# A change to a kernel

A Trainium2 kernel in Tile for eight cores. Each change is traced through the code before it is run; then its result is given, and at the end why.

## The inputs

From the reference program:

~~~python
kernel_name = 'mk_seq_preln_d1_jaxref_r4_31269d'
~~~

The reference program's inputs, by name, type and shape, before any split over the cores:

~~~text
L0_attn_hidden_states: bfloat16 [1, 2048, 1024]
L0_attn_wq: bfloat16 [1024, 1024]
L0_attn_bq: bfloat16 [1024]
L0_attn_wk: bfloat16 [1024, 1024]
L0_attn_bk: bfloat16 [1024]
L0_attn_wv: bfloat16 [1024, 1024]
L0_attn_bv: bfloat16 [1024]
L0_attn_wl: bfloat16 [1024, 1024]
L0_attn_bl: bfloat16 [1024]
L0_ffn_w1: bfloat16 [2752, 1024]
L0_ffn_w2: bfloat16 [2752, 1024]
L0_ffn_w3: bfloat16 [1024, 2752]
~~~

## The kernel

This version passes the check below.

~~~python
from contextlib import ExitStack
from concourse import bass, mybir
from concourse.masks import make_identity
F32 = mybir.dt.float32
BF16 = mybir.dt.bfloat16
FP16 = mybir.dt.float16
I16 = mybir.dt.int16
ALU = mybir.AluOpType
ACT = mybir.ActivationFunctionType
AX = mybir.AxisListType
AXES = ("core_a", "core_b", "hbm")
GROUPS = [list(range(8))]
NF4 = [-1.0, -0.6961928009986877, -0.5250730514526367, -0.39491748809814453, -0.28444138169288635,
       -0.18477343022823334, -0.09105003625154495, 0.0, 0.07958029955625534, 0.16093020141124725,
       0.24611230194568634, 0.33791524171829224, 0.44070982933044434, 0.5626170039176941,
       0.7229568362236023, 1.0]
QS = 32767.0
ACT_STEPS = [14, 0, 13, 1]
DVE_STEPS = [7, 6, 8, 5, 9, 4, 10, 3, 11, 2, 12]
W12 = [(0, 6), (6, 11), (11, 16), (16, 22)]
W3 = [(0, 0, 11), (1, 0, 7), (1, 7, 11)]
NY = 2
BATCHES = [[7, 14, 6, 8, 0, 5, 9, 4], [13, 10, 3, 1, 11, 2, 12]]
NMAX = 1536
def fp16(v):
    import struct
    return struct.unpack("e", struct.pack("e", v))[0]
def input_shard_spec():
    return {
        "L0_attn_hidden_states": (None, AXES, None),
        "L0_attn_wq": (None, AXES),
        "L0_attn_wk": (None, AXES),
        "L0_attn_wv": (None, AXES),
        "L0_ffn_w1": (None, AXES),
        "L0_ffn_w2": (None, AXES),
    }
def kernel(tc, ins, outs):
    nc = tc.nc
    x_in = ins["L0_attn_hidden_states"][0]
    wqkv = [ins["L0_attn_wq"], ins["L0_attn_wk"], ins["L0_attn_wv"]]
    bqkv = [ins["L0_attn_bq"], ins["L0_attn_bk"], ins["L0_attn_bv"]]
    w1, w2, w3 = ins["L0_ffn_w1"], ins["L0_ffn_w2"], ins["L0_ffn_w3"]
    out = outs[0]
    pid = nc.sync.partition_id()
    es = ExitStack()
    ET = mybir.EngineType
    with es:
        es.enter_context(tc.manual_schedule(engines={ET.PE, ET.Activation, ET.DVE, ET.Pool}))
        big = es.enter_context(tc.sbuf_pool(name="big", bufs=1, reuse_waits="tile"))
        const = es.enter_context(tc.sbuf_pool(name="const", bufs=1))
        qp = es.enter_context(tc.sbuf_pool(name="quant", bufs=1))
        psA = es.enter_context(tc.psum_pool(name="psA", bufs=1))
        psM = es.enter_context(tc.psum_pool(name="psM", bufs=2))
        psT = es.enter_context(tc.psum_pool(name="psT", bufs=2))
        XB = 49152
        nblk = [(t1 - t0) * 2 - (1 if t1 == 22 else 0) for t0, t1 in W12] + [j1 - j0 for _, j0, j1 in W3]
        NW = len(W12)
        NCH = len(nblk)
        wqkvT = big.tile([128, 8, 3072], BF16, name="wqkvT", offset=0)
        w12T = [None] * len(W12)
        off = XB
        for c in range(NY):
            w12T[c] = big.tile([128, 8, nblk[c] * 128], BF16, name=f"w12T{c}", offset=off)
            off += 2048 * nblk[c]
        keep = es.enter_context(tc.sbuf_pool(name="keep", bufs=1))
        apool_es = ExitStack()
        ap = apool_es.enter_context(tc.sbuf_pool(name="attn", bufs=1))
        x = ap.tile([128, 2, 1024], BF16, name="x")
        wraw = ap.tile([128, 3, 1024], BF16, name="wraw", tag="U")
        def load_w(i, eng=nc.sync):
            eng.dma_start(out=wraw[:, i, :].rearrange("p (t c) -> p t c", c=128),
                              in_=wqkv[i].rearrange("(t p) c -> p t c", p=128))
        ident = const.tile([128, 128], BF16, name="ident")
        make_identity(nc, ident[:])
        load_w(0)
        load_w(1)
        nc.sync.dma_start(out=x[:, 0, :], in_=x_in[0:128, :])
        raws = {}
        def load(c, eng):
            if c < NW:
                t0, t1 = W12[c]
                raw = qp.tile([128, NMAX], BF16, name=f"raw{c}", tag="raw", bufs=2)
                full = min(t1, 21)
                dst = raw[:, 0:(full - t0) * 256].rearrange("p (t s c) -> p t s c", s=2, c=128)
                for s, w in enumerate((w1, w2)):
                    eng.dma_start(out=dst[:, :, s, :], in_=w[t0 * 128:full * 128, :].rearrange("(t p) c -> p t c", p=128))
                    if t1 == 22:
                        eng.dma_start(out=raw[64 * s:64 * s + 64, (21 - t0) * 256:(21 - t0) * 256 + 128],
                                      in_=w[2688:2752, :])
            else:
                b, j0, j1 = W3[c - NW]
                raw = qp.tile([128, NMAX], BF16, name=f"raw{c}", tag="raw", bufs=2)
                if j1 == 11:
                    nc.vector.memset(raw[64:128, (11 - j0) * 128 - 64:(11 - j0) * 128], 0.0)
                rows = w3[bass.ds(pid * 64 + b * 512, 64), :]
                for a in range(2):
                    e = min(a * 1408 + j1 * 128, 2752)
                    s = a * 1408 + j0 * 128
                    nc.sync.dma_start(out=raw[64 * a:64 * a + 64, 0:e - s], in_=rows[:, s:e])
            raws[c] = raw
        load(0, nc.sync)
        nc.sync.dma_start(out=x[:, 1, :], in_=x_in[128:256, :])
        biasp = ap.tile([128, 3072], BF16, name="biasp")
        nc.vector.memset(biasp[:], 0.0)
        ones = const.tile([128, 128], BF16, name="ones")
        nc.vector.memset(ones[:], 1.0)
        neghalf = const.tile([128, 1], F32, name="neghalf")
        nc.gpsimd.memset(neghalf[:], -0.5)
        nbias = const.tile([128, len(ACT_STEPS)], F32, name="nbias")
        id32 = const.tile([128, 32], BF16, name="id32")
        step_w = const.tile([128, 15, 32], FP16, name="step_w")
        weight = {}
        for ks in (range(7, 15), range(6, -1, -1)):
            have = 0.0
            for k in ks:
                want = NF4[k + 1] if k >= 7 else -NF4[k]
                d = 2.0 * fp16((want - have) * 0.5)
                have += d
                weight[k] = d
        offset = 0.0
        for j, k in enumerate(ACT_STEPS):
            offset += (0.5 if k >= 7 else -0.5) * weight[k]
            nc.gpsimd.memset(nbias[:, j:j + 1], -(NF4[k] + NF4[k + 1]) * 0.5 * QS)
        def step_consts():
            for j in range(4):
                nc.vector.tensor_copy(id32[32 * j:32 * j + 32, :], ident[32 * j:32 * j + 32, 32 * j:32 * j + 32])
            for k in range(15):
                w = weight[k] * 0.5 if k in ACT_STEPS else (weight[k] if k >= 7 else -weight[k])
                nc.vector.tensor_scalar(step_w[:, k, :], id32[:], w, None, op0=ALU.mult)
        def transpose_cols(src, n, dst):
            g = 0
            while g < n:
                w = min(1024, n - g)
                pt = psT.tile([128, 1024], BF16, name="pt", tag="pt")
                for b in range(0, w, 128):
                    nc.tensor.transpose(pt[:, b:b + 128], src[:, g + b:g + b + 128], ident[:])
                nc.scalar.copy(dst[:, g:g + w], pt[:, 0:w])
                g += w
        def ln_T(src, T):
            st = ap.tile([128, 2, 6], F32, name="st", tag="st", bufs=2)
            for h in range(2):
                nc.vector.bn_stats(st[:, h, :], src[:, h * 512:(h + 1) * 512])
            mv = ap.tile([128, 2], F32, name="mv", tag="mv", bufs=2)
            nc.vector.bn_aggr(mv[:], st[:])
            rs = ap.tile([128, 1], F32, name="rs", tag="rs", bufs=2)
            nc.vector.tensor_scalar(rs[:], mv[:, 1:2], 1e-5, None, op0=ALU.add)
            nc.gpsimd.tensor_tensor(rs[:], rs[:], neghalf[:], op=ALU.pow)
            xn = ap.tile([128, 1024], BF16, name="xn", tag="xn", bufs=2)
            nc.vector.tensor_scalar(xn[:], src, mv[:, 0:1], rs[:], op0=ALU.subtract, op1=ALU.mult)
            pt = psT.tile([128, 1024], BF16, name="pt", tag="pt")
            for k in range(8):
                nc.tensor.transpose(pt[:, k * 128:(k + 1) * 128], xn[:, k * 128:(k + 1) * 128], ident[:])
            return pt
        xT = ap.tile([128, 8, 256], BF16, name="xT")
        xTv = ap.tile([128, 8, 256], BF16, name="xTv")
        col1 = ExitStack()
        cc = col1.enter_context(tc.collective(replica_groups=GROUPS, sems=3 + NY,
                                              shared_outs=[wqkvT[:]] + [w12T[c][:] for c in range(NY)]))
        def send(cc, sem, dst, src):
            inc = cc.remote_dma_broadcast_einops(dst, src, remote_sem=sem, repeat="R p f -> S p R f")
            cc.wait_inc(sem, inc, acquire=[dst])
        def share_qkv(i):
            wst = ap.tile([128, 1024], BF16, name=f"wst{i}", tag=f"wst{i}")
            transpose_cols(wraw[:, i, :], 1024, wst)
            send(cc, cc.sems[i], wqkvT[:, :, i * 1024:(i + 1) * 1024], wst[:])
        share_qkv(0)
        load_w(2, nc.scalar)
        load(1, nc.scalar)
        for i in range(3):
            nc.scalar.dma_start(out=biasp[0:1, i * 1024:(i + 1) * 1024], in_=bqkv[i][:].unsqueeze(0))
        pts = []
        for T in range(2):
            if T == 0:
                share_qkv(1)
            pt = ln_T(x[:, T, :], T)
            nc.scalar.copy(xT[:, :, T * 128:(T + 1) * 128], pt[:].rearrange("p (k t) -> p k t", k=8))
            nc.scalar.copy(
                xTv[:, :, T * 128:(T + 1) * 128].rearrange("p k (c n) -> p k c n", c=4),
                pt[:].rearrange("p (k n c) -> p k c n", k=8, c=4))
        share_qkv(2)
        step_consts()
        GATE = [0]
        qx = [None]
        hook = [lambda ready: None]
        clock = {"dve": 0.0, "pe": 0.0}
        arrive = {}
        w3T = [None] * len(W3)
        def dve(us, after_pe=False):
            if after_pe:
                clock["dve"] = max(clock["dve"], clock["pe"] + 0.2)
            clock["dve"] += us
        def pe(us, ready=0.0):
            clock["pe"] = max(clock["pe"], ready) + us
        def quant_stream():
            colls = [col1]
            cur = [cc, 3]
            def next_block(shared, sems):
                colls[0].close()
                colls[0] = ExitStack()
                cur[0] = colls[0].enter_context(tc.collective(replica_groups=GROUPS, sems=sems,
                                                              shared_outs=[t[:] for t in shared]))
                cur[1] = 0
            def wrap_up(c, tail):
                nb = nblk[c]
                dve(0.1 + 4 * ((nb + 3) // 4) * 128 / 960, after_pe=True)
                res, parts = finish(c, *tail)
                yield True
                hook[0](clock["dve"] + 0.2)
                stg = transposed(c, res, parts)
                yield from share(c, stg)
            def parts_of(c):
                nb = nblk[c]
                L = (nb + 3) // 4
                full = nb - 3 * L
                return ([(128, 0, full)] if full else []) + ([(96, full, L)] if full < L else [])
            def spread_absmax(c, A, am16):
                nb = nblk[c]
                L = (nb + 3) // 4
                for j in range(4):
                    for g in range(4):
                        m = 2 * min(L, nb - g * L)
                        if m > 0:
                            nc.tensor.matmul(A[32 * g:32 * g + 32, j, 384:384 + m], id32[32 * j:32 * j + 32, :],
                                             am16[32 * j:32 * j + 32, 2 * g * L:2 * g * L + m],
                                             start=True, stop=True, tile_position=(32 * j, 32 * g))
                ams = qp.tile([128, 24], F32, name="ams", tag="ams", bufs=2)
                views = []
                for np_, y0, y1 in parts_of(c):
                    v = ams[0:np_, 8 * y0:8 * y1].rearrange("p (j b) -> p j b", j=4)
                    nc.scalar.copy(v, A[0:np_, :, 384 + 2 * y0:384 + 2 * y1])
                    views.append(v)
                return views
            def finish(c, A, ams):
                res = qp.tile([128, 4, 384], BF16, name="res", tag="res", bufs=1)
                for (np_, y0, y1), v in zip(parts_of(c), ams):
                    nc.vector.scalar_tensor_tensor(
                        res[0:np_, :, y0 * 128:y1 * 128].rearrange("p j (b e) -> p j b e", e=64),
                        A[0:np_, :, y0 * 128:y1 * 128].rearrange("p j (b e) -> p j b e", e=64), offset,
                        v.unsqueeze(3).to_broadcast([np_, 4, 2 * (y1 - y0), 64]),
                        op0=ALU.add, op1=ALU.mult)
                return res, parts_of(c)
            def transposed(c, res, parts):
                nb = nblk[c]
                L = (nb + 3) // 4
                stg = qp.tile([128, NMAX], BF16, name="stg", tag="stg", bufs=2)
                for np_, y0, y1 in parts:
                    ng = np_ // 32
                    for y in range(y0, y1):
                        pt = psT.tile([128, 4, 128], BF16, name="pt", tag="pt")
                        for j in range(4):
                            nc.tensor.transpose(pt[:, j, 0:np_], res[0:np_, j, y * 128:y * 128 + 128],
                                                ident[0:np_, 0:np_])
                        sv = stg[:, 0:4 * L * 128].rearrange("p (g y j r) -> p y g j r", g=4, j=4, r=32)
                        nc.scalar.copy(sv[:, y, 0:ng], pt[:, :, 0:np_].rearrange("p j (g r) -> p g j r", r=32))
                        pe(0.3)
                return stg
            def share(c, stg):
                n = nblk[c] * 128
                if c == NY:
                    while GATE[0] < 2:
                        yield False
                    o = 0
                    for k in range(NY, NW):
                        w12T[k] = big.tile([128, 8, nblk[k] * 128], BF16, name=f"w12T{k}", offset=o)
                        o += 2048 * nblk[k]
                    next_block(w12T[NY:NW], NW - NY)
                if c == NW:
                    while GATE[0] < 3:
                        yield False
                    o = XB
                    for k in range(len(W3)):
                        w3T[k] = big.tile([128, 8, nblk[NW + k] * 128], BF16, name=f"w3T{k}", offset=o)
                        o += 2048 * nblk[NW + k]
                    next_block(w3T, len(W3))
                dst = w12T[c] if c < NW else w3T[c - NW]
                send(cur[0], cur[0].sems[cur[1]], dst[:], stg[:, 0:n])
                cur[1] += 1
                arrive[c] = max(clock["dve"], clock["pe"]) + 3.0 + n * 0.0057
                if c == NCH - 1:
                    colls[0].close()
            def prepare(c):
                nb = nblk[c]
                n = nb * 128
                raw = raws.pop(c)
                rv = raw[:, 0:n].rearrange("p (b e) -> p b e", e=64)
                am = qp.tile([128, NMAX // 64], BF16, name="am", tag="am", bufs=2)
                z = qp.tile([128, NMAX // 64], F32, name="z", tag="z", bufs=2)
                r = qp.tile([128, NMAX // 64], F32, name="r", tag="r", bufs=2)
                b = 2 * nb
                nc.vector.tensor_reduce(am[:, 0:b], rv, axis=AX.X, op=ALU.max, apply_absolute_value=True)
                nc.vector.tensor_scalar(z[:, 0:b], am[:, 0:b], 0.0, None, op0=ALU.is_equal)
                nc.vector.tensor_tensor(z[:, 0:b], z[:, 0:b], am[:, 0:b], op=ALU.add)
                nc.vector.reciprocal(r[:, 0:b], z[:, 0:b])
                dve(n / 960 + 0.6)
                yield True
                q = qp.tile([128, NMAX], I16, name="q", tag="q", bufs=1)
                nc.vector.scalar_tensor_tensor(
                    q[:, 0:n].rearrange("p (b e) -> p b e", e=64), rv, QS,
                    r[:, 0:b].unsqueeze(2).to_broadcast([128, b, 64]), op0=ALU.mult, op1=ALU.mult)
                dve(n / 960 + 0.1)
                if c + 2 < NCH:
                    load(c + 2, nc.sync)
                return q, am
            tail = None
            pe_end = 0.0
            for c in range(NCH):
                q, am = yield from prepare(c)
                if tail is not None:
                    yield from wrap_up(c - 1, tail)
                    tail = None
                yield True
                if c == 1:
                    while GATE[0] < 1:
                        yield False
                nb = nblk[c]
                n = nb * 128
                L = (nb + 3) // 4
                A = psA.tile([128, 4, 512], F32, name="acc", tag="A")
                ams = spread_absmax(c, A, am)
                done = 0
                nd = na = 0
                clock["dve"] = max(clock["dve"], pe_end)
                for batch in BATCHES:
                    masks = []
                    for k in batch:
                        b = (NF4[k] + NF4[k + 1]) * 0.5 * QS
                        if k in ACT_STEPS:
                            pool, tag, bufs = (qp, "sg", 3) if na < 3 or c < 2 else (qx[0], "sgx", 1)
                            m = pool.tile([128, NMAX], FP16, name="sg", tag=tag, bufs=bufs)
                            j = ACT_STEPS.index(k)
                            nc.scalar.activation(m[:, 0:n], q[:, 0:n], ACT.Sign, bias=nbias[:, j:j + 1], scale=1.0)
                            na += 1
                        else:
                            pool, tag, bufs = (qp, "m", 6) if nd < 6 or c < 2 else (qx[0], "mx", 5)
                            m = pool.tile([128, NMAX], FP16, name="m", tag=tag, bufs=bufs)
                            nc.vector.tensor_scalar(m[:, 0:n], q[:, 0:n], b, None,
                                                    op0=ALU.is_gt if k >= 7 else ALU.is_le)
                            dve(n / 3840 + 0.07)
                            nd += 1
                        masks.append((k, m))
                    yield True
                    hook[0](clock["dve"] + 0.4)
                    for kk, mm in masks:
                        for j in range(4):
                            for g in range(4):
                                w = 128 * min(L, nb - g * L)
                                if w > 0:
                                    nc.tensor.matmul(A[32 * g:32 * g + 32, j, 0:w],
                                                     step_w[32 * j:32 * j + 32, kk, :],
                                                     mm[32 * j:32 * j + 32, g * L * 128:g * L * 128 + w],
                                                     start=(done == 0), stop=(done == 14),
                                                     tile_position=(32 * j, 32 * g))
                        done += 1
                    pe(0.2 + len(masks) * (0.02 + L * 0.06), clock["dve"] + 0.4)
                    yield True
                pe_end = clock["pe"]
                tail = (A, ams)
                if c == 0:
                    yield from wrap_up(0, tail)
                    tail = None
            yield from wrap_up(NCH - 1, tail)
        stream = quant_stream()
        over = [False]
        def step():
            try:
                return next(stream)
            except StopIteration:
                over[0] = True
                return False
        def pump(us):
            t = clock["dve"] + us
            while not over[0] and clock["dve"] < t:
                if not step():
                    return
        x1 = keep.tile([128, 2, 1024], F32, name="x1")
        x2T = keep.tile([128, 8, 256], BF16, name="x2T")
        def proj(T, i):
            y = ap.tile([128, 1024], BF16, name=f"qkv{T}{i}", tag=f"wst{i}" if T else f"qkv{i}")
            for h in range(2):
                pm = psM.tile([128, 512], F32, name="pm", tag="pm")
                o = i * 1024 + h * 512
                for k in range(8):
                    lhs = (xTv if i == 2 else xT)[:, k, T * 128:(T + 1) * 128]
                    nc.tensor.matmul(pm[:], lhs, wqkvT[:, k, o:o + 512], start=(k == 0), stop=False)
                nc.tensor.matmul(pm[:], ones[:], biasp[:, o:o + 512], start=False, stop=True)
                nc.scalar.copy(y[:, h * 512:(h + 1) * 512], pm[:])
            return y
        def to_heads(i, y):
            if i < 2:
                t = ap.tile([128, 32, 32], BF16, name=f"hd{i}", tag=f"hd{i}", bufs=2 - i)
                nc.vector.transpose(t[:].rearrange("p i h -> p h i"), y[:].rearrange("p (h d) -> p h d", d=32))
            else:
                t = ap.tile([128, 32, 33], BF16, name="vT", tag="vT")
                nc.gpsimd.memset(t[:, :, 32:33], 1.0)
                nc.vector.transpose(t[:, :, 0:32].rearrange("p n d -> p d n"), y[:].rearrange("p (t d) -> p d t", d=32))
            return t
        def scores(qT, kT):
            S = psA.tile([128, 4, 512], F32, name="S", tag="A")
            for i in range(32):
                c, i4 = i % 4, i // 4
                for j in range(4):
                    nc.tensor.matmul(S[32 * c:32 * c + 32, j, i4 * 32:i4 * 32 + 32],
                                     qT[32 * j:32 * j + 32, i, :], kT[32 * j:32 * j + 32, i, :],
                                     start=True, stop=True, tile_position=(32 * j, 32 * c))
            return S
        def softmax(S):
            Sv = S[:, :, 0:256].rearrange("p j (i t) -> p j i t", t=32)
            mx = ap.tile([128, 4, 8], F32, name="mx", tag="mx")
            nc.vector.tensor_reduce(mx[:], Sv, axis=AX.X, op=ALU.max)
            sp = ap.tile([128, 3072], BF16, name="sp", tag="U")
            sd = sp[:, 0:2048].bitcast(F32)
            P = sp[:, 2048:3072]
            nc.vector.tensor_tensor(sd.rearrange("p (j i t) -> p j i t", j=4, t=32), Sv,
                                    mx[:].unsqueeze(3).to_broadcast([128, 4, 8, 32]), op=ALU.subtract)
            nc.scalar.activation(P, sd, ACT.Exp, scale=32.0 ** -0.5)
            return P
        def context(PT, vT):
            O = psA.tile([128, 4, 512], F32, name="O", tag="A")
            for i4 in range(8):
                for j in range(4):
                    n = 8 * j + i4
                    for c in range(4):
                        nc.tensor.matmul(O[32 * j:32 * j + 32, c, i4 * 33:i4 * 33 + 33],
                                         PT[32 * c:32 * c + 32, n, :], vT[32 * c:32 * c + 32, n, :],
                                         start=True, stop=True, tile_position=(32 * c, 32 * j))
            return O
        def normalize(O):
            Ov = O[:, :, 0:264].rearrange("p c (i e) -> p c i e", e=33)
            rz = ap.tile([128, 4, 8], F32, name="rz", tag="rz")
            nc.vector.reciprocal(rz[:], Ov[:, :, :, 32])
            ctx = ap.tile([128, 32, 32], BF16, name="ctx", tag="ctx")
            nc.vector.tensor_tensor(ctx[:].rearrange("p (i c) d -> p c i d", c=4), Ov[:, :, :, 0:32],
                                    rz[:].unsqueeze(3).to_broadcast([128, 4, 8, 32]), op=ALU.mult)
            return ctx
        def x1T(T, ctx):
            ctxT = ap.tile([128, 1024], BF16, name="ctxT", tag="ctxT")
            nc.vector.transpose(ctxT[:].rearrange("p (h d) -> p d h", d=32), ctx[:].rearrange("p m d -> p d m"))
            nc.vector.tensor_tensor(x1[:, T, :], x[:, T, :], ctxT[:], op=ALU.add)
        def transposeP(P):
            PT = ap.tile([128, 32, 32], BF16, name="PT", tag="PT")
            nc.vector.transpose(PT[:].rearrange("p a b -> p (a b)"), P)
            return PT
        def steps(k):
            for _ in range(k):
                step()
        steps(2)
        q0 = proj(0, 0)
        steps(3)
        qT = to_heads(0, q0)
        q1 = proj(1, 0)
        steps(2)
        k0 = proj(0, 1)
        qT1 = to_heads(0, q1)
        while 0 not in arrive:
            step()
        kT = to_heads(1, k0)
        v0 = proj(0, 2)
        S0 = scores(qT, kT)
        k1 = proj(1, 1)
        P0 = softmax(S0)
        steps(1)
        PT = transposeP(P0)
        vT = to_heads(2, v0)
        v1 = proj(1, 2)
        O0 = context(PT, vT)
        kT = to_heads(1, k1)
        ctx0 = normalize(O0)
        S1 = scores(qT1, kT)
        x1T(0, ctx0)
        P1 = softmax(S1)
        ln2a = ln_T(x1[:, 0, :], 0)
        nc.scalar.copy(x2T[:, :, 0:128], ln2a[:].rearrange("p (k t) -> p k t", k=8))
        PT = transposeP(P1)
        vT = to_heads(2, v1)
        O1 = context(PT, vT)
        steps(1)
        ctx1 = normalize(O1)
        GATE[0] = 1
        x1T(1, ctx1)
        ln2b = ln_T(x1[:, 1, :], 1)
        nc.scalar.copy(x2T[:, :, 128:256], ln2b[:].rearrange("p (k t) -> p k t", k=8))
        steps(2)
        GATE[0] = 2
        apool_es.close()
        ap2 = es.enter_context(tc.sbuf_pool(name="ffn", bufs=1, reuse_waits="tile"))
        hT = ap2.tile([128, 22, 256], BF16, name="hT")
        qx[0] = ap2
        clock["dve"] = clock["pe"] = 0.0
        for c in arrive:
            arrive[c] = 0.0
        pend = []
        def mults():
            m, t, sl, gu, ready = pend.pop(0)
            clock["dve"] = max(clock["dve"], ready)
            nc.vector.tensor_tensor(hT[0:m, t, :], sl[0:m], gu[0:m, 1, :], op=ALU.mult)
            dve(0.35)
        def due():
            while pend and pend[0][4] <= clock["dve"]:
                mults()
        def fill_until(ready):
            while not over[0] and not (ready() and clock["pe"] <= clock["dve"] + 1.5):
                if not step():
                    break
                due()
        def ffn1_tile(c, t):
            t0, t1 = W12[c]
            m = 128 if t < 21 else 64
            o = (t - t0) * 256
            if len(pend) >= 2:
                mults()
            gu = psM.tile([128, 2, 256], F32, name="gu", tag="pm")
            for s in range(2):
                for k in range(8):
                    nc.tensor.matmul(gu[0:m, s, :], w12T[c][:, k, o + s * m:o + s * m + m], x2T[:, k, :],
                                     start=(k == 0), stop=(k == 7))
            pe(2.15, arrive[c])
            sl = ap2.tile([128, 256], F32, name="sl", tag="sl", bufs=3)
            nc.scalar.activation(sl[0:m], gu[0:m, 0, :], ACT.Silu)
            pend.append((m, t, sl, gu, clock["pe"] + 0.8))
        tiles = [(c, t) for c in range(NW) for t in range(*W12[c])]
        def arrived(c, slack=0.5):
            return c in arrive and arrive[c] <= max(clock["dve"], clock["pe"]) + slack
        def next_tile():
            c, t = tiles.pop(0)
            ffn1_tile(c, t)
            due()
            if not any(c < NY for c, _ in tiles):
                GATE[0] = 3
        def filler(ready):
            while tiles and clock["pe"] + 0.5 < ready and arrived(tiles[0][0], 0.0):
                next_tile()
        hook[0] = filler
        while tiles:
            fill_until(lambda: not tiles or arrived(tiles[0][0]))
            if tiles:
                next_tile()
        while pend:
            mults()
        ys = {}
        ysb = ap2.tile([128, 2, 2, 512], BF16, name="ysb")
        def ffn2(k, Ts=(0, 1)):
            b, j0, j1 = W3[k]
            if j0 == 0:
                ys[b] = [psM.tile([128, 512], F32, name=f"y{b}{T}", tag="pm") for T in range(2)]
            for j in range(j0, j1):
                fill_until(lambda: arrived(NW + k))
                for a in range(2):
                    t = 11 * a + j
                    m = 128 if t < 21 else 64
                    for T in Ts:
                        nc.tensor.matmul(
                            ys[b][T][:], hT[0:m, t, T * 128:(T + 1) * 128],
                            w3T[k][0:m, :, (j - j0) * 128 + a * 64:(j - j0) * 128 + a * 64 + 64],
                            start=(j == 0 and a == 0), stop=(j == 10 and a == 1))
                pe(0.54 * len(Ts), arrive[NW + k])
        def add_residual(b, T):
            nc.vector.tensor_tensor(ysb[:, b, T, :], x1[:, T, b * 512:(b + 1) * 512], ys[b][T][:], op=ALU.add)
        ffn2(0)
        for T in range(2):
            add_residual(0, T)
        ffn2(1)
        while not over[0]:
            step()
        every = [big.tile([128, 8, 512], BF16, name=f"every{i}", offset=8192 * i) for i in range(4)]
        with tc.collective(replica_groups=GROUPS, sems=4, shared_outs=[e[:] for e in every]) as cc2:
            for b in range(2):
                for T in range(2):
                    i = 2 * b + T
                    if b == 1:
                        ffn2(2, (T,))
                        add_residual(1, T)
                    send(cc2, cc2.sems[i], every[i][:], ysb[:, b, T, :])
                    ov = out[0].rearrange("(r T p) (b e) -> b T p r e", r=8, T=2, b=2)[b, T]
                    for h in range(2):
                        eng = nc.sync if h == 0 else nc.scalar
                        eng.dma_start(out=ov[:, 4 * h:4 * h + 4], in_=every[i][:, 4 * h:4 * h + 4])
~~~

## The check

Each version is built for the chip and then run in the instruction-level simulator with its race detector on. The run must end, and the outputs must be finite and agree with the reference within bounds. A version can fail by a data race, a semaphore race, a deadlock, NaN or inf, wrong values, a read of memory that it has not written, or a refusal by the build. The simulator fills memory that was never written with NaN and refuses most reads of bytes that still belong to an earlier tile. Tile gives a tile its slot at its first write; tiles of one tag take their slots in the order in which the code first writes them, while other ready work may be reordered; a deadlock over slots is found when the kernel is built.

## Change 1, to the kernel above

~~~diff
--- before.py
+++ after.py
@@ -98,7 +98,6 @@
                     s = a * 1408 + j0 * 128
                     nc.sync.dma_start(out=raw[64 * a:64 * a + 64, 0:e - s], in_=rows[:, s:e])
             raws[c] = raw
-        load(0, nc.sync)
         nc.sync.dma_start(out=x[:, 1, :], in_=x_in[128:256, :])
         biasp = ap.tile([128, 3072], BF16, name="biasp")
         nc.vector.memset(biasp[:], 0.0)
@@ -136,7 +135,7 @@
                     nc.tensor.transpose(pt[:, b:b + 128], src[:, g + b:g + b + 128], ident[:])
                 nc.scalar.copy(dst[:, g:g + w], pt[:, 0:w])
                 g += w
-        def ln_T(src, T):
+        def layernorm(src):
             st = ap.tile([128, 2, 6], F32, name="st", tag="st", bufs=2)
             for h in range(2):
                 nc.vector.bn_stats(st[:, h, :], src[:, h * 512:(h + 1) * 512])
@@ -147,6 +146,8 @@
             nc.gpsimd.tensor_tensor(rs[:], rs[:], neghalf[:], op=ALU.pow)
             xn = ap.tile([128, 1024], BF16, name="xn", tag="xn", bufs=2)
             nc.vector.tensor_scalar(xn[:], src, mv[:, 0:1], rs[:], op0=ALU.subtract, op1=ALU.mult)
+            return xn
+        def tokT(xn):
             pt = psT.tile([128, 1024], BF16, name="pt", tag="pt")
             for k in range(8):
                 nc.tensor.transpose(pt[:, k * 128:(k + 1) * 128], xn[:, k * 128:(k + 1) * 128], ident[:])
@@ -163,21 +164,28 @@
             wst = ap.tile([128, 1024], BF16, name=f"wst{i}", tag=f"wst{i}")
             transpose_cols(wraw[:, i, :], 1024, wst)
             send(cc, cc.sems[i], wqkvT[:, :, i * 1024:(i + 1) * 1024], wst[:])
+        def put_xT(T, xn):
+            pt = tokT(xn)
+            nc.scalar.copy(xT[:, :, T * 128:(T + 1) * 128], pt[:].rearrange("p (k t) -> p k t", k=8))
+            return pt
+        def put_xTv(T, pt):
+            nc.scalar.copy(
+                xTv[:, :, T * 128:(T + 1) * 128].rearrange("p k (c n) -> p k c n", c=4),
+                pt[:].rearrange("p (k n c) -> p k c n", k=8, c=4))
         share_qkv(0)
+        xn0 = layernorm(x[:, 0, :])
+        share_qkv(1)
+        load(0, nc.scalar)
         load_w(2, nc.scalar)
+        pt0 = put_xT(0, xn0)
+        xn1 = layernorm(x[:, 1, :])
+        pt1 = put_xT(1, xn1)
+        share_qkv(2)
+        put_xTv(0, pt0)
+        put_xTv(1, pt1)
         load(1, nc.scalar)
         for i in range(3):
             nc.scalar.dma_start(out=biasp[0:1, i * 1024:(i + 1) * 1024], in_=bqkv[i][:].unsqueeze(0))
-        pts = []
-        for T in range(2):
-            if T == 0:
-                share_qkv(1)
-            pt = ln_T(x[:, T, :], T)
-            nc.scalar.copy(xT[:, :, T * 128:(T + 1) * 128], pt[:].rearrange("p (k t) -> p k t", k=8))
-            nc.scalar.copy(
-                xTv[:, :, T * 128:(T + 1) * 128].rearrange("p k (c n) -> p k c n", c=4),
-                pt[:].rearrange("p (k n c) -> p k c n", k=8, c=4))
-        share_qkv(2)
         step_consts()
         GATE = [0]
         qx = [None]
@@ -235,7 +243,7 @@
                 for (np_, y0, y1), v in zip(parts_of(c), ams):
                     nc.vector.scalar_tensor_tensor(
                         res[0:np_, :, y0 * 128:y1 * 128].rearrange("p j (b e) -> p j b e", e=64),
-                        A[0:np_, :, y0 * 128:y1 * 128].rearrange("p j (b e) -> p j b e", e=64), offset,
+                        A[0:np_, :, y0 * 128:y1 * 128].rearrange("p j (b e) -> p j b e", e=64), offset if c else 0.0,
                         v.unsqueeze(3).to_broadcast([np_, 4, 2 * (y1 - y0), 64]),
                         op0=ALU.add, op1=ALU.mult)
                 return res, parts_of(c)
@@ -293,7 +301,8 @@
                 nc.vector.reciprocal(r[:, 0:b], z[:, 0:b])
                 dve(n / 960 + 0.6)
                 yield True
-                q = qp.tile([128, NMAX], I16, name="q", tag="q", bufs=1)
+                pool, tag = (qp, "q") if c < 2 or c % 2 else (qx[0], "qx")
+                q = pool.tile([128, NMAX], I16, name="q", tag=tag, bufs=1)
                 nc.vector.scalar_tensor_tensor(
                     q[:, 0:n].rearrange("p (b e) -> p b e", e=64), rv, QS,
                     r[:, 0:b].unsqueeze(2).to_broadcast([128, b, 64]), op0=ALU.mult, op1=ALU.mult)
@@ -309,14 +318,9 @@
                     yield from wrap_up(c - 1, tail)
                     tail = None
                 yield True
-                if c == 1:
-                    while GATE[0] < 1:
-                        yield False
                 nb = nblk[c]
                 n = nb * 128
                 L = (nb + 3) // 4
-                A = psA.tile([128, 4, 512], F32, name="acc", tag="A")
-                ams = spread_absmax(c, A, am)
                 done = 0
                 nd = na = 0
                 clock["dve"] = max(clock["dve"], pe_end)
@@ -324,7 +328,12 @@
                     masks = []
                     for k in batch:
                         b = (NF4[k] + NF4[k + 1]) * 0.5 * QS
-                        if k in ACT_STEPS:
+                        if k in ACT_STEPS and c == 0:
+                            m = qp.tile([128, NMAX], FP16, name="sg", tag="sg", bufs=3)
+                            nc.vector.tensor_scalar(m[:, 0:n], q[:, 0:n], b, 2.0 if k >= 7 else -2.0,
+                                                    op0=ALU.is_gt if k >= 7 else ALU.is_le, op1=ALU.mult)
+                            dve(n / 3840 + 0.07)
+                        elif k in ACT_STEPS:
                             pool, tag, bufs = (qp, "sg", 3) if na < 3 or c < 2 else (qx[0], "sgx", 1)
                             m = pool.tile([128, NMAX], FP16, name="sg", tag=tag, bufs=bufs)
                             j = ACT_STEPS.index(k)
@@ -339,6 +348,11 @@
                             nd += 1
                         masks.append((k, m))
                     yield True
+                    if done == 0:
+                        while c == 1 and GATE[0] < 1:
+                            yield False
+                        A = psA.tile([128, 4, 512], F32, name="acc", tag="A")
+                        ams = spread_absmax(c, A, am)
                     hook[0](clock["dve"] + 0.4)
                     for kk, mm in masks:
                         for j in range(4):
@@ -374,9 +388,10 @@
                     return
         x1 = keep.tile([128, 2, 1024], F32, name="x1")
         x2T = keep.tile([128, 8, 256], BF16, name="x2T")
-        def proj(T, i):
-            y = ap.tile([128, 1024], BF16, name=f"qkv{T}{i}", tag=f"wst{i}" if T else f"qkv{i}")
-            for h in range(2):
+        def proj(T, i, halves=(0, 1), y=None):
+            if y is None:
+                y = ap.tile([128, 1024], BF16, name=f"qkv{T}{i}", tag=f"wst{i}" if T else f"qkv{i}")
+            for h in halves:
                 pm = psM.tile([128, 512], F32, name="pm", tag="pm")
                 o = i * 1024 + h * 512
                 for k in range(8):
@@ -443,43 +458,47 @@
         def steps(k):
             for _ in range(k):
                 step()
+        q0 = proj(0, 0)
         steps(2)
-        q0 = proj(0, 0)
-        steps(3)
         qT = to_heads(0, q0)
+        steps(1)
         q1 = proj(1, 0)
         steps(2)
         k0 = proj(0, 1)
         qT1 = to_heads(0, q1)
+        steps(1)
+        kT = to_heads(1, k0)
+        steps(1)
+        S0 = scores(qT, kT)
+        v0 = proj(0, 2)
         while 0 not in arrive:
             step()
-        kT = to_heads(1, k0)
-        v0 = proj(0, 2)
-        S0 = scores(qT, kT)
         k1 = proj(1, 1)
         P0 = softmax(S0)
         steps(1)
         PT = transposeP(P0)
         vT = to_heads(2, v0)
-        v1 = proj(1, 2)
         O0 = context(PT, vT)
+        v1 = proj(1, 2, (0,))
+        ctx0 = normalize(O0)
         kT = to_heads(1, k1)
-        ctx0 = normalize(O0)
         S1 = scores(qT1, kT)
+        proj(1, 2, (1,), v1)
         x1T(0, ctx0)
         P1 = softmax(S1)
-        ln2a = ln_T(x1[:, 0, :], 0)
-        nc.scalar.copy(x2T[:, :, 0:128], ln2a[:].rearrange("p (k t) -> p k t", k=8))
+        xn0 = layernorm(x1[:, 0, :])
         PT = transposeP(P1)
         vT = to_heads(2, v1)
         O1 = context(PT, vT)
+        pt0 = tokT(xn0)
+        nc.scalar.copy(x2T[:, :, 0:128], pt0[:].rearrange("p (k t) -> p k t", k=8))
         steps(1)
         ctx1 = normalize(O1)
         GATE[0] = 1
         x1T(1, ctx1)
-        ln2b = ln_T(x1[:, 1, :], 1)
-        nc.scalar.copy(x2T[:, :, 128:256], ln2b[:].rearrange("p (k t) -> p k t", k=8))
-        steps(2)
+        xn1 = layernorm(x1[:, 1, :])
+        pt1 = tokT(xn1)
+        nc.scalar.copy(x2T[:, :, 128:256], pt1[:].rearrange("p (k t) -> p k t", k=8))
         GATE[0] = 2
         apool_es.close()
         ap2 = es.enter_context(tc.sbuf_pool(name="ffn", bufs=1, reuse_waits="tile"))
~~~

### Trace

**Step 1. Hunks in order.**
- `load(0, nc.sync)` is removed from the sync queue. It returns as `load(0, nc.scalar)` after `share_qkv(1)` (tag `raw`, 2 slots).
- `ln_T` is split into `layernorm` (tags `st`, `mv`, `rs`, `xn`) and `tokT` (PSUM tag `pt` in `psT`, 2 slots).
- `put_xT` and `put_xTv` split the two ACT copies out of each `pt`. The order is now share 0, layernorm 0, share 1, loads, `put_xT` 0, layernorm 1, `put_xT` 1, share 2, `put_xTv` 0, `put_xTv` 1.
- `finish` adds 0.0 instead of `offset` for chunk 0.
- `q` takes tag `qx` in `qx[0]` for even c from 2 up.
- The gate and the allocation of `A` move behind the first batch's masks.
- Chunk 0 makes its Sign steps on DVE.
- `proj` gains `halves` and `y`.
- The attention order and the `steps` counts change, and the last `steps(2)` is removed.

**Step 2. Loads.** Raw slots are first written as raw0, then raw1, both from the scalar queue. `load(2)` follows in `prepare(0)` after the read of raw0. For chunk 0, t1 is 6, so `full` is 6 and the load is 1536 columns, equal to `NMAX`. `load_w(2, nc.scalar)` still precedes `share_qkv(2)`, which reads `wraw[:, 2, :]`. The `biasp` rows are still loaded before any `proj`. Nothing is left unwritten here.

**Step 3. Do two `pt` slots carry the new order?** The pool is `psT`, `bufs=2`. It cannot hide a third slot: `psA` takes [128, 4, 512] F32, four banks; `psM` two; `psT` two; eight in all. `transpose_cols` with n = 1024 makes one `pt` per share. First writes in code order:
- share 0: slot a, freed by its `nc.scalar.copy(dst...)`.
- share 1: slot b, freed the same way.
- `pt0` from `tokT(xn0)`: slot a. Read by the `xT` copy and later by `put_xTv(0, pt0)`.
- `pt1` from `tokT(xn1)`: slot b. Read by the `xT` copy and later by `put_xTv(1, pt1)`.
- share 2: needs a or b.

A tile's release depends on all of its accessors. `pt0` is therefore not released by the `xT` copy; its last reader is `nc.scalar.copy(xTv[...], pt[...])`, written after `share_qkv(2)`. The same holds for `pt1`. Both slots are held when share 2's first transpose wants one.

**Step 4. Can the late readers run first?** They need only `pt0` and `pt1`, which are already written, so their data are ready. The question is the order on ACT. The kernel enters `tc.manual_schedule(engines={ET.PE, ET.Activation, ET.DVE, ET.Pool})`, which names Activation and PE. Read plainly, the order of these engines is the order in the code. The ACT order is then:
1. `xT` copy of `pt0`
2. `xT` copy of `pt1`
3. `nc.scalar.copy(dst[:, g:g + w], pt[:, 0:w])` of share 2
4. `xTv` copy of `pt0`
5. `xTv` copy of `pt1`

Item 3 waits for share 2's PE transposes. Those wait for a `pt` slot. The slot waits for item 4 or 5. Items 4 and 5 stand behind item 3 on ACT, whose queue the Trainium skill's PSUM page calls strict FIFO. The cycle closes within one engine pair. Before the change, each `pt` had both copies written right after its transposes and before the next `pt`, so this cycle did not exist. If the scheduler could hoist items 4 and 5, the cycle would open; the printed line naming Activation speaks against that.

**Step 5. Chunk 0 arithmetic.** For k ≥ 7, half weight times 2·is_gt gives w·gt, and Sign plus the offset share 0.5w gives the same. For k < 7, half weight times −2·is_le gives −w·le, which equals 0.5w·Sign − 0.5w. With these steps the offset must be 0, and it is. The values agree. Tag `sg` keeps 3 slots; batch one uses two (14, 0), batch two reuses one after the matmuls of batch one, which are already written.

**Step 6. Generator steps against `qx[0]` and tag `A`.** Yields for chunk 0:
- 1: after the reciprocal
- 2: after `q`
- 3: masks of batch one
- 4: `A` and its matmuls
- 5: masks of batch two
- 6: its matmuls
- 7: `finish`

The calls are `steps(2)`, `steps(1)`, `steps(2)`, `steps(1)`, `steps(1)`, reaching yield 7 before `scores(qT, kT)`. `finish`, the last reader of chunk 0's `A`, is thus written before `S0` takes tag `A`.

The `while 0 not in arrive` loop runs step 8, which shares chunk 0 and stops in `prepare(1)`. The next `steps(1)` makes `q` of chunk 1, and the last one makes its first 8 masks: `m` 6 slots, `sg` 2. Chunk 1's `A` is requested only in the next step, after `GATE[0] = 2` and after `O1` has been read. `prepare(2)` comes later still, so `qx[0]` is already `ap2`.

**Step 7. Attention order.** `S0`, `O0`, `S1`, `O1` each have their readers (`softmax`, `normalize`) written before the next tile of tag `A`. `kT` on tag `hd1`, one slot, is rewritten after `scores(qT, kT)`. `v1` gets both halves before `to_heads(2, v1)`. In this phase `tokT` and its copy stand together, so step 3's pattern does not recur.

**Step 8. Space.** The new `qx` slot is 3072 bytes per partition in `ffn`. The large parts after the attention pool closes are 94208 (`big`), 12288 (`keep`), 39936 (`ffn` with `qx`) and 46080 (`quant`), which is 192512 plus a few KiB of small tiles. About 212992 is usable, so the growth fits.

**Step 9. Weighing.** Arithmetic, gates, tag `A` and space hold. What remains is the third `pt` at `share_qkv(2)`: two slots, both held by readers that stand later on ACT than the copy that needs the third. It would be met before any attention work, and a slot deadlock is found at build. The forecast is a deadlock; the only doubt is whether the scheduler may move the `xTv` copies forward.

Verdict before the run: it deadlocks (chance of passing: 10 in 100).

### Result

The version deadlocked.

~~~text
concourse.bass_interp.DeadlockException: Deadlock detected!
Tile pt_225 (needed by I-226, InstMatmult from kernel.py::135) is waiting for a slot of tag 'pt' (without tag= or offset=, a tile's tag is its name) of pool 'psT' (bufs=2); all of that tag's slots are held by pt_194, pt_214.
If the tiles on a line above must be live at the same time, raise bufs= for their tag or give some of them another tag.
Core 0, ins I-227, InstMatmult from kernel.py::135 deadlocked waiting for instruction I-226, InstMatmult from kernel.py::135 to start in instruction I-227
Core 0, ins I-228, InstMatmult from kernel.py::135 deadlocked waiting for instruction I-227, InstMatmult from kernel.py::135 to start in instruction I-228
Core 0, ins I-230, InstMatmult from kernel.py::135 deadlocked waiting for instruction I-229, InstMatmult from kernels/tile_own_c
~~~

## Trying a fix

Steps 3 and 4 found this: pt_225, wanted by I-226, is share 2's `pt`; pt_194 and pt_214 are `pt0` and `pt1`. One slot must be released by an ACT copy ahead of share 2's own; moving only `put_xTv(0, pt0)` supplies it.

~~~diff
--- before.py
+++ after.py
@@ -181,6 +181,6 @@
         xn1 = layernorm(x[:, 1, :])
         pt1 = put_xT(1, xn1)
+        put_xTv(0, pt0)
         share_qkv(2)
-        put_xTv(0, pt0)
         put_xTv(1, pt1)
         load(1, nc.scalar)
~~~

Both readers of `pt0` now stand on ACT before share 2's copy and need only finished transposes, so share 2 gets that slot while `pt1` keeps the other. The next `pt` comes after `put_xTv(1, pt1)`. No space is added. The remaining risk is a fault behind the first: the late `A`, the `qx` slot or the seven steps before `S0`. Recounted, chunk 0's `finish` precedes `S0` and chunk 1's `A` follows `O1`'s reader, so a pass is likely. Chance of passing: 88 in 100.

The patched version passed the check.

The run confirms that one freed slot is enough for share 2 and that no later fault stops the check; the patched version was not run on a chip. The patch cures the fault for the check. It gives up one part of the change's order: the `xTv` copy of `pt0` again stands before share 2's copy on ACT. Moving `put_xTv(1, pt1)` instead would by the same rule free the other slot, but was not run.

## Why change 1 failed

The rule that decides the case is that a tile is released only after all its accessors, and that an engine under `tc.manual_schedule` keeps the order of the code; the first comes from Tile, the second from the kernel's line naming Activation. In the passing kernel both copies of a `pt` were written before the next `pt` was asked for, so two slots were enough.

On a chip. The build stops while the instructions are being ordered, so no program exists and nothing reaches a chip.

The trace in hindsight. The forecast was right, by the right cause. Step 3 decided it, with the third `pt` at `share_qkv(2)`, and step 4 supplied the cycle, resting on a plain reading of `tc.manual_schedule`. The result settles step 4's open doubt: the late copies were not moved forward. The pass of the patched version agrees with steps 5 to 8, which found nothing else in the way.

To carry over. When a change postpones the last reader of a tile past the next first write of its tag, count the tiles of that tag whose last reader is still to come at that write against `bufs`. If they fill every slot, see whether at least one of them can have its last reader run without the waiting work: a reader cannot if it needs that work's result, or if it stands behind an instruction that does on an engine under manual order.
